# Stage 2 attention loop: new placement of the sum-of-squares matmul on TensorE and of the table-building steps around the variance step on VectorE

A Trainium2 kernel in raw Bass, reviewed for correctness before it was run.

## The reference

~~~python
import numpy as np
import jax
import jax.numpy as jnp
def _softmax(x, axis=-1):
    return jax.nn.softmax(x, axis=axis)
def _gelu(x):
    return jax.nn.gelu(x, approximate=True)
def _silu(x):
    return jax.nn.silu(x)
def _sigmoid(x):
    return jax.nn.sigmoid(x)
def _layernorm(x, axis=-1, eps=1e-05):
    m = jnp.mean(x, axis=axis, keepdims=True)
    v = jnp.var(x, axis=axis, keepdims=True)
    return (x - m) / jnp.sqrt(v + eps)
def _scatter_add(tgt, idx, src, axis=0):
    return tgt.at[idx].add(src)
def _segment_sum(src, seg, n):
    return jax.ops.segment_sum(src, seg, n)
kernel_name = 'mk_adaln_attn_ffn_d1_seqx_r8_b8c92d'
def setup_inputs(seed: int=0):
    np.random.seed(seed)
    _w = jnp.asarray
    def _rec_inputs():
        import jax
        import jax.numpy as jnp
        _rk = jax.random.key(seed)
        x = -0.000125 + 0.9999 * jax.random.normal(jax.random.fold_in(_rk, 1), (128, 32, 512), jnp.float32)
        _lenS = 32 - jax.random.randint(jax.random.fold_in(_rk, 7), (128,), 0, max(1, 32 // 4) + 1, jnp.int32)
        _lenS2 = 32 - jax.random.randint(jax.random.fold_in(_rk, 8), (128,), 0, max(1, 32 // 4) + 1, jnp.int32)
        cond_128 = 0.0061147 + 1.02565 * jax.random.normal(jax.random.fold_in(_rk, 11), (128, 128), jnp.float32)
        fside_S_0 = -0.022604 + 0.987366 * jax.random.normal(jax.random.fold_in(_rk, 12), (32,), jnp.float32)
        return (x, cond_128, fside_S_0)
    x, cond_128, fside_S_0 = _rec_inputs()
    def _L0_cond_setup():
        import jax, jax.numpy as jnp
        import numpy as np
        K = 8
        T = 1.0
        D_EMBD = 128
        IN_C = 32
        OUT_C = 32
        BS = 32
        H = 512
        HID = 128
        key = jax.random.key(seed)
        ks = jax.random.split(key, 10)
        s = lambda fan_in: 1.0 / np.sqrt(fan_in)
        return {'x': jax.random.normal(ks[0], (BS, IN_C, H), dtype=jnp.float32), 'embedding': jax.random.normal(ks[1], (BS, D_EMBD), dtype=jnp.float32), 'W0': jax.random.normal(ks[2], (D_EMBD, HID), dtype=jnp.float32) * s(D_EMBD), 'b0': jnp.zeros((HID,), dtype=jnp.float32), 'W1': jax.random.normal(ks[3], (HID, HID), dtype=jnp.float32) * s(HID), 'b1': jnp.zeros((HID,), dtype=jnp.float32), 'W2': jax.random.normal(ks[4], (HID, K), dtype=jnp.float32) * s(HID), 'b2': jnp.zeros((K,), dtype=jnp.float32), 'weight': jax.random.normal(ks[5], (K, OUT_C, IN_C, 1), dtype=jnp.float32) * s(IN_C), 'bias_k': jax.random.normal(ks[6], (K, OUT_C), dtype=jnp.float32) * 0.1}
    _L0_cond_all = _L0_cond_setup()
    _L0_cond_in = {k: v for k, v in _L0_cond_all.items() if k in ('W0', 'b0', 'W1', 'b1', 'W2', 'b2', 'weight', 'bias_k')}
    del _L0_cond_all
    def _L0_attn_setup():
        import jax, jax.numpy as jnp
        import numpy as np
        from jax import lax
        H = 64
        P = 64
        N = 128
        G = 8
        K = 4
        D_MODEL = 512
        I = H * P
        GN = G * N
        CONV_DIM = I + 2 * GN
        PROJ = I + CONV_DIM + H
        EPS = 1e-05
        GROUP_SIZE = I // G
        def _reference_tuple_inner(hidden_states, in_proj_w, conv_weight, conv_bias, dt_bias, A_log, D, norm_weight, out_proj_w):
            B, L, _ = hidden_states.shape
            proj = jnp.einsum('bld,pd->blp', hidden_states, in_proj_w)
            gate = proj[..., :I]
            hbc = proj[..., I:I + CONV_DIM]
            dt = proj[..., -H:]
            pad = jnp.pad(hbc, ((0, 0), (K - 1, 0), (0, 0)))
            conv = conv_bias
            for k in range(K):
                conv = conv + pad[:, k:k + L, :] * conv_weight[:, k]
            xBC = jax.nn.silu(conv)
            x = xBC[..., :I].reshape(B, L, H, P)
            Bm = xBC[..., I:I + GN].reshape(B, L, G, N)
            Cm = xBC[..., I + GN:].reshape(B, L, G, N)
            hpg = H // G
            B_h = jnp.repeat(Bm, hpg, axis=2)
            C_h = jnp.repeat(Cm, hpg, axis=2)
            dt_p = jax.nn.softplus(dt + dt_bias)
            A = -jnp.exp(A_log)
            dA = jnp.exp(dt_p * A)
            dtx = dt_p[..., None] * x
            def step(state, inp):
                dA_t, dtx_t, B_t, C_t = inp
                state = state * dA_t[..., None, None] + dtx_t[..., None] * B_t[:, :, None, :]
                y_t = jnp.einsum('bhpn,bhn->bhp', state, C_t)
                return (state, y_t)
            xs = (jnp.moveaxis(dA, 1, 0), jnp.moveaxis(dtx, 1, 0), jnp.moveaxis(B_h, 1, 0), jnp.moveaxis(C_h, 1, 0))
            state0 = jnp.zeros((B, H, P, N), jnp.float32)
            final_state, ys = lax.scan(step, state0, xs)
            y = jnp.moveaxis(ys, 0, 1) + x * D[None, None, :, None]
            y = y.reshape(B, L, I)
            yg = y.reshape(B, L, G, GROUP_SIZE)
            var = jnp.mean(yg * yg, axis=-1, keepdims=True)
            yn = (yg * lax.rsqrt(var + EPS)).reshape(B, L, I) * norm_weight
            yn = yn * jax.nn.silu(gate)
            out = jnp.einsum('bli,di->bld', yn, out_proj_w)
            conv_state_new = jnp.moveaxis(hbc[:, L - (K - 1):, :], 1, 2)
            return (out, conv_state_new, final_state)
        key = jax.random.key(seed)
        ks = jax.random.split(key, 6)
        B, L = (2, 256)
        s = 0.02
        return {'hidden_states': jax.random.normal(ks[0], (B, L, D_MODEL), jnp.float32), 'in_proj_w': jax.random.normal(ks[1], (PROJ, D_MODEL), jnp.float32) * s, 'conv_weight': jax.random.normal(ks[2], (CONV_DIM, K), jnp.float32) * s, 'conv_bias': jnp.zeros((CONV_DIM,), jnp.float32), 'dt_bias': jnp.ones((H,), jnp.float32), 'A_log': jnp.log(jnp.arange(1, H + 1, dtype=jnp.float32)), 'D': jnp.ones((H,), jnp.float32), 'norm_weight': jnp.ones((I,), jnp.float32), 'out_proj_w': jax.random.normal(ks[3], (D_MODEL, I), jnp.float32) * s}
    _L0_attn_all = _L0_attn_setup()
    _L0_attn_in = {k: v for k, v in _L0_attn_all.items() if k in ('in_proj_w', 'conv_weight', 'conv_bias', 'dt_bias', 'A_log', 'D', 'norm_weight', 'out_proj_w')}
    del _L0_attn_all
    def _L0_cond2_setup():
        import jax, jax.numpy as jnp
        import numpy as np
        from jax import lax
        N, C_IN, L = (32, 32, 512)
        C_OUT, K, GROUPS = (32, 9, 4)
        C_DIM, PAD, STRIDE = (128, 4, 1)
        key = jax.random.key(seed)
        k1, k2, k3, k4, k5 = jax.random.split(key, 5)
        x = jax.random.normal(k1, (N, C_IN, L), dtype=jnp.float32)
        c = jax.random.normal(k2, (N, C_DIM), dtype=jnp.float32)
        weight = jax.random.normal(k3, (C_OUT, C_IN // GROUPS, K), dtype=jnp.float32)
        c_weight = jax.random.normal(k4, (C_OUT, C_DIM), dtype=jnp.float32)
        bias = jax.random.normal(k5, (C_OUT,), dtype=jnp.float32)
        return {'x': x, 'c': c, 'weight': weight, 'c_weight': c_weight, 'bias': bias}
    _L0_cond2_all = _L0_cond2_setup()
    _L0_cond2_in = {k: v for k, v in _L0_cond2_all.items() if k in ('weight', 'c_weight')}
    del _L0_cond2_all
    def _L0_ffn_setup():
        import jax, jax.numpy as jnp
        import numpy as np
        B_L, B_H = (4, 8)
        LIN_SLOPE, LIN_INTER, EST_T = (1.0, 0.0, 64.0)
        BATCH, SEQ, IN_F, OUT_F = (4, 256, 512, 512)
        MAX_BITS = 8
        def dequant_kbit(qweight, lut, bit):
            O, I32 = (qweight.shape[1], qweight.shape[2])
            shifts = jnp.arange(32, dtype=jnp.int32)
            idx = jnp.zeros((O, I32 * 32), dtype=jnp.int32)
            for p in range(bit):
                bits = (qweight[p][:, :, None] >> shifts & 1).reshape(O, I32 * 32)
                idx = idx | bits << p
            return jnp.take_along_axis(lut, idx, axis=1)
        key = jax.random.key(seed)
        k = jax.random.split(key, 5)
        x = jax.random.normal(k[0], (BATCH, SEQ, IN_F), dtype=jnp.float32)
        qweight = jax.random.randint(k[1], (MAX_BITS, OUT_F, IN_F // 32), 0, 2147483647, dtype=jnp.int32)
        lut4 = jax.random.normal(k[2], (OUT_F, 2 ** B_L), dtype=jnp.float32) * 0.02
        lut8 = jax.random.normal(k[3], (OUT_F, 2 ** B_H), dtype=jnp.float32) * 0.02
        bias = jax.random.normal(k[4], (OUT_F,), dtype=jnp.float32) * 0.01
        return {'x': x, 'qweight': qweight, 'lut4': lut4, 'lut8': lut8, 'bias': bias}
    _L0_ffn_all = _L0_ffn_setup()
    _L0_ffn_in = {k: v for k, v in _L0_ffn_all.items() if k in ('qweight', 'lut4', 'lut8', 'bias')}
    del _L0_ffn_all
    return {'x': x, 'cond_128': cond_128, 'fside_S_0': fside_S_0, 'L0_cond_W0': _L0_cond_in['W0'], 'L0_cond_b0': _L0_cond_in['b0'], 'L0_cond_W1': _L0_cond_in['W1'], 'L0_cond_b1': _L0_cond_in['b1'], 'L0_cond_W2': _L0_cond_in['W2'], 'L0_cond_b2': _L0_cond_in['b2'], 'L0_cond_weight': _L0_cond_in['weight'], 'L0_cond_bias_k': _L0_cond_in['bias_k'], 'L0_attn_in_proj_w': _L0_attn_in['in_proj_w'], 'L0_attn_conv_weight': _L0_attn_in['conv_weight'], 'L0_attn_conv_bias': _L0_attn_in['conv_bias'], 'L0_attn_dt_bias': _L0_attn_in['dt_bias'], 'L0_attn_A_log': _L0_attn_in['A_log'], 'L0_attn_D': _L0_attn_in['D'], 'L0_attn_norm_weight': _L0_attn_in['norm_weight'], 'L0_attn_out_proj_w': _L0_attn_in['out_proj_w'], 'L0_cond2_weight': _L0_cond2_in['weight'], 'L0_cond2_c_weight': _L0_cond2_in['c_weight'], 'L0_ffn_qweight': _L0_ffn_in['qweight'], 'L0_ffn_lut4': _L0_ffn_in['lut4'], 'L0_ffn_lut8': _L0_ffn_in['lut8'], 'L0_ffn_bias': _L0_ffn_in['bias']}
def reference(x, cond_128, fside_S_0, L0_cond_W0, L0_cond_b0, L0_cond_W1, L0_cond_b1, L0_cond_W2, L0_cond_b2, L0_cond_weight, L0_cond_bias_k, L0_attn_in_proj_w, L0_attn_conv_weight, L0_attn_conv_bias, L0_attn_dt_bias, L0_attn_A_log, L0_attn_D, L0_attn_norm_weight, L0_attn_out_proj_w, L0_cond2_weight, L0_cond2_c_weight, L0_ffn_qweight, L0_ffn_lut4, L0_ffn_lut8, L0_ffn_bias):
    import jax
    import jax.numpy as jnp
    def _L0_cond_ref(x, embedding, W0, b0, W1, b1, W2, b2, weight, bias_k):
        import jax, jax.numpy as jnp
        import numpy as np
        K = 8
        T = 1.0
        D_EMBD = 128
        IN_C = 32
        OUT_C = 32
        BS = 32
        H = 512
        HID = 128
        h = jax.nn.gelu(embedding @ W0 + b0, approximate=False)
        h = jax.nn.gelu(h @ W1 + b1, approximate=False)
        att = jax.nn.softmax((h @ W2 + b2) / T, axis=-1)
        agg_w = jnp.einsum('bk,koi->boi', att, weight[..., 0])
        agg_b = att @ bias_k
        out = jnp.einsum('boi,bih->boh', agg_w, x) + agg_b[:, :, None]
        return out
    def _L0_attn_ref(hidden_states, in_proj_w, conv_weight, conv_bias, dt_bias, A_log, D, norm_weight, out_proj_w):
        import jax, jax.numpy as jnp
        import numpy as np
        from jax import lax
        H = 64
        P = 64
        N = 128
        G = 8
        K = 4
        D_MODEL = 512
        I = H * P
        GN = G * N
        CONV_DIM = I + 2 * GN
        PROJ = I + CONV_DIM + H
        EPS = 1e-05
        GROUP_SIZE = I // G
        def _reference_tuple_inner(hidden_states, in_proj_w, conv_weight, conv_bias, dt_bias, A_log, D, norm_weight, out_proj_w):
            B, L, _ = hidden_states.shape
            proj = jnp.einsum('bld,pd->blp', hidden_states, in_proj_w)
            gate = proj[..., :I]
            hbc = proj[..., I:I + CONV_DIM]
            dt = proj[..., -H:]
            pad = jnp.pad(hbc, ((0, 0), (K - 1, 0), (0, 0)))
            conv = conv_bias
            for k in range(K):
                conv = conv + pad[:, k:k + L, :] * conv_weight[:, k]
            xBC = jax.nn.silu(conv)
            x = xBC[..., :I].reshape(B, L, H, P)
            Bm = xBC[..., I:I + GN].reshape(B, L, G, N)
            Cm = xBC[..., I + GN:].reshape(B, L, G, N)
            hpg = H // G
            B_h = jnp.repeat(Bm, hpg, axis=2)
            C_h = jnp.repeat(Cm, hpg, axis=2)
            dt_p = jax.nn.softplus(dt + dt_bias)
            A = -jnp.exp(A_log)
            dA = jnp.exp(dt_p * A)
            dtx = dt_p[..., None] * x
            def step(state, inp):
                dA_t, dtx_t, B_t, C_t = inp
                state = state * dA_t[..., None, None] + dtx_t[..., None] * B_t[:, :, None, :]
                y_t = jnp.einsum('bhpn,bhn->bhp', state, C_t)
                return (state, y_t)
            xs = (jnp.moveaxis(dA, 1, 0), jnp.moveaxis(dtx, 1, 0), jnp.moveaxis(B_h, 1, 0), jnp.moveaxis(C_h, 1, 0))
            state0 = jnp.zeros((B, H, P, N), jnp.float32)
            final_state, ys = lax.scan(step, state0, xs)
            y = jnp.moveaxis(ys, 0, 1) + x * D[None, None, :, None]
            y = y.reshape(B, L, I)
            yg = y.reshape(B, L, G, GROUP_SIZE)
            var = jnp.mean(yg * yg, axis=-1, keepdims=True)
            yn = (yg * lax.rsqrt(var + EPS)).reshape(B, L, I) * norm_weight
            yn = yn * jax.nn.silu(gate)
            out = jnp.einsum('bli,di->bld', yn, out_proj_w)
            conv_state_new = jnp.moveaxis(hbc[:, L - (K - 1):, :], 1, 2)
            return (out, conv_state_new, final_state)
        return _reference_tuple_inner(hidden_states, in_proj_w, conv_weight, conv_bias, dt_bias, A_log, D, norm_weight, out_proj_w)[0]
    def _L0_cond2_ref(x, c, weight, c_weight, bias):
        import jax, jax.numpy as jnp
        import numpy as np
        from jax import lax
        N, C_IN, L = (32, 32, 512)
        C_OUT, K, GROUPS = (32, 9, 4)
        C_DIM, PAD, STRIDE = (128, 4, 1)
        out = lax.conv_general_dilated(x, weight, window_strides=(STRIDE,), padding=[(PAD, PAD)], dimension_numbers=('NCH', 'OIH', 'NCH'), feature_group_count=GROUPS)
        ctx = jnp.einsum('nd,od->no', c, c_weight)
        out = out + ctx[:, :, None] + bias[None, :, None]
        return out
    def _L0_ffn_ref(x, qweight, lut4, lut8, bias):
        import jax, jax.numpy as jnp
        import numpy as np
        B_L, B_H = (4, 8)
        LIN_SLOPE, LIN_INTER, EST_T = (1.0, 0.0, 64.0)
        BATCH, SEQ, IN_F, OUT_F = (4, 256, 512, 512)
        MAX_BITS = 8
        def dequant_kbit(qweight, lut, bit):
            O, I32 = (qweight.shape[1], qweight.shape[2])
            shifts = jnp.arange(32, dtype=jnp.int32)
            idx = jnp.zeros((O, I32 * 32), dtype=jnp.int32)
            for p in range(bit):
                bits = (qweight[p][:, :, None] >> shifts & 1).reshape(O, I32 * 32)
                idx = idx | bits << p
            return jnp.take_along_axis(lut, idx, axis=1)
        e = jnp.linalg.norm(x, axis=-1) * LIN_SLOPE + LIN_INTER
        mask = e > EST_T
        w_l = dequant_kbit(qweight, lut4, B_L)
        w_h = dequant_kbit(qweight, lut8, B_H)
        y_l = jnp.einsum('bsi,oi->bso', x, w_l)
        y_h = jnp.einsum('bsi,oi->bso', x, w_h)
        y = jnp.where(mask[..., None], y_h, y_l) + bias
        return y
    x = x + _L0_attn_ref(_L0_cond_ref(x, cond_128, L0_cond_W0, L0_cond_b0, L0_cond_W1, L0_cond_b1, L0_cond_W2, L0_cond_b2, L0_cond_weight, L0_cond_bias_k), L0_attn_in_proj_w, L0_attn_conv_weight, L0_attn_conv_bias, L0_attn_dt_bias, L0_attn_A_log, L0_attn_D, L0_attn_norm_weight, L0_attn_out_proj_w)
    x = x + _L0_ffn_ref(_L0_cond2_ref(x, cond_128, L0_cond2_weight, L0_cond2_c_weight, fside_S_0), L0_ffn_qweight, L0_ffn_lut4, L0_ffn_lut8, L0_ffn_bias)
    return x
_drawn_inputs = setup_inputs
def setup_inputs(seed=0):
    import zlib
    import numpy as np
    out = dict(_drawn_inputs(seed))
    spreads = {'L0_cond_b0': (0.0, 0.8),
     'L0_cond_b1': (0.0, 0.8),
     'L0_cond_b2': (0.0, 2.0),
     'L0_attn_conv_bias': (0.0, 0.1),
     'L0_attn_dt_bias': (1.0, 0.6),
     'L0_attn_D': (1.0, 0.6),
     'L0_attn_norm_weight': (1.0, 0.6)}
    factors = {'L0_cond_W0': 4.013,
     'L0_cond_W1': 3.731,
     'L0_cond_W2': 3.563,
     'L0_cond_bias_k': 8.0,
     'L0_attn_conv_weight': 8.0,
     'L0_attn_A_log': 64.0,
     'L0_ffn_bias': 63.846}
    for name, (base, spread) in spreads.items():
        noise = np.random.default_rng([zlib.crc32(name.encode()), seed]).standard_normal(out[name].shape)
        drawn = base * np.exp(spread * noise) if base else spread * noise
        out[name] = jnp.asarray(drawn.astype(out[name].dtype))
    for name, factor in factors.items():
        out[name] = (out[name] * factor).astype(out[name].dtype)
    return out
~~~

## The kernel before

This version passed the check below.

Parts that the change does not touch are left out, as marked.

~~~python
from contextlib import ExitStack
import concourse.bass as bass
from concourse import mybir
F32 = mybir.dt.float32
F32R = mybir.dt.float32r
I32 = mybir.dt.int32
U8 = mybir.dt.uint8
ALU = mybir.AluOpType
ACT = mybir.ActivationFunctionType
AX = mybir.AxisListType
ds = bass.ds
P = 128
NB, L, DM = 128, 32, 512
TOK = NB * L
BLK = 512
NBLK = TOK // BLK
TT = BLK // P
BT = P // L
KC = DM // P
H, HP, NS, G = 64, 64, 128, 8
INNER = H * HP
GN = G * NS
CONV = INNER + 2 * GN
HG = H // G
GI = INNER // G
CT = GI // P
TAPS = 4
EPS = 1e-5
NEXP = 8
NCODE = 256
OT = DM // P
NIT = G * NBLK
NW4, NW8 = 15, 17
NLOW = 16
KW = 9
R = 4
NQ = (KW - 1 + R - 1) // R + 1
MW = P + NQ - 1
CG = 8
NSQ = 2
NCBQ = KW * R
MASK_T2 = 64.0 * 64.0 * (1.0 + 2.0 ** -23)
DECAY_FLOOR = -200.0
LOGA_CAP = 85.0
PASSES = ((0, 0), (0, 1), (1, 0))
NCV = 2 + CT
NPJ_ALL = NCV + CT
NWC = NCV + CT + KC
SEGB = TT * HG * L // 512
NSTAGE = 4
PREP = 8
NLD, NLD2 = 10, 4
TOP = 163808
LINE = 512
RAW_AT = TOP - 4 * (TOK + 2 * TT * DM)
WT_BYTES = 4 * NPJ_ALL * 2 * DM
HT_BYTES = 4 * 2 * KC * BLK
# ... lines 58 to 60 left out
CTX_AT = X2_AT + 4 * TT * DM
BIAS_AT = CTX_AT + 4 * TOK
PROJ_BANK = (0, 1, 2, 0, 1, 2, 0, 1, 2, 0)
# ... lines 64 to 77 left out
def stage1(nc, a, sh):
    with ExitStack() as ctx:
        def sb(name, shape, dt=F32):
            return ctx.enter_context(nc.sbuf_tensor(name, shape, dt))
        def sem(name):
            return ctx.enter_context(nc.semaphore(name))
# ... lines 84 to 122 left out
        p_mlp = ctx.enter_context(nc.psum_tensor("p_mlp", [P, 512], F32))
        p_agg = sh.p_cv
        p_wdt = ctx.enter_context(nc.psum_tensor("p_wdt", [P, 512], F32))
        p_h = [ctx.enter_context(nc.psum_tensor(f"p_h{u}", [P, 512], F32)) for u in range(2)] + p_agg
        p_dt = [ctx.enter_context(nc.psum_tensor(f"p_dt{u}", [P, 512], F32)) for u in range(2)]
# ... lines 128 to 156 left out
        with nc.Block() as block:
# ... lines 158 to 206 left out
            def _(pool):
# ... lines 208 to 218 left out
                pool.iota(sh.code_no[:, :], pattern=[[1, NLOW]], base=0, channel_multiplier=0,
                          allow_small_or_imprecise_dtypes=True).then_inc(s_const, 1)
                pool.memset(sh.mask_cb[:, :], 1.0).then_inc(s_const, 1)
                pool.memset(sh.mask_gt[:, :], 1.0).then_inc(s_const, 1)
# ... lines 223 to 233 left out
                pool.memset(sh.neg_half[:, :], -0.5).then_inc(s_const, 1)
                pool.memset(sh.ones[:, :], 1.0).then_inc(s_const, 1)
                pool.memset(byte_ones[:, :], 1).then_inc(s_const, 1)
            @block.tensor
            def _(pe):
# ... lines 239 to 242 left out
                pe.wait_ge(s_dve, 2)
                pe.matmul(p_mlp[:, 256:256 + NB], w0[:, :], cond_t[:, :], start=True, stop=True).then_inc(s_pe, 1)
                pe.matmul(p_h[0][:, 0:L], cond_t[:, :], cw_t[:, :], start=True, stop=True).then_inc(s_pe, 1)
                pe.wait_ge(s_act, 1)
                pe.matmul(p_mlp[:, 384:384 + NB], w1[:, :], h1[:, :], start=True, stop=True).then_inc(s_pe, 1)
                pe.wait_ge(s_act, 2)
                pe.matmul(p_mlp[:, 192:192 + NEXP], h2[:, :], w2[:, :], start=True, stop=True).then_inc(s_pe, 1)
                pe.wait_ge(s_dve, 6)
                pe.transpose(p_agg[0][0:NEXP, 0:NB], att[:, :], sh.ident[:, :]).then_inc(s_pe, 1)
                pe.wait_ge(s_dve, 7)
                for u in range(2):
                    pe.matmul(p_agg[u][:, :], att_t[:, :], experts[:, u * 512:(u + 1) * 512], start=True, stop=True)
                pe.matmul(p_mlp[:, 208:208 + L], att_t[:, :], bias_k[:, :], start=True, stop=True).then_inc(s_pe, 1)
                pe.wait_ge(s_ld2, 16 * NLD2)
                for k in range(KC):
# ... lines 258 to 267 left out
                def pair_of_blocks(jj, first):
                    def mix_chunk(u, k):
                        j = 2 * jj + u
                        pe.wait_ge(s_lo, KC * j + k + 1)
                        for t in range(TT):
                            pe.matmul(p_h[k][:, t * P:(t + 1) * P], xb[u][:, t, k * P:(k + 1) * P],
                                      mix[:, ds(TT * j + t, 1), :].rearrange("p o n -> p (o n)"),
                                      start=(t == 0), stop=False, skip_group_check=True)
                        pe.matmul(p_h[k][:, :], ones_row[:, :], aggb_row[:, ds(BLK * j, BLK)],
                                  start=False, stop=True, skip_group_check=True).then_inc(s_hp, 1)
                    def dt_block(u):
                        j = 2 * jj + u
# ... lines 280 to 298 left out
                    if not first:
                        turn_dt(2 * jj - 1, 1)
                pair_of_blocks(0, True)
                for jj in range(1, NBLK // 2):
                    pair_of_blocks(jj, False)
# ... lines 304 to 306 left out
            def _(act):
# ... lines 308 to 346 left out
                for b in (1, 2, 3):
                    act.activation(sh.low_bits[:, b, :, :].rearrange("p t (w k s) -> p t w k s", s=8, k=4), by_position(bits[:, b, :, :]),
                                   ACT.Copy).then_inc(s_plane, 1)
                high_pair(0, True)
                with act.Fori(1, NBLK // 2) as jj:
                    high_pair(jj, False)
# ... lines 353 to 357 left out
            def _(dve):
                bit_words = bits[:, :, :, :].rearrange("p n t i -> p (n t i)").bitcast(I32)
                WORDS = OT * DM // 4
# ... lines 361 to 375 left out
                dve.wait_ge(s_dve, 3)
                dve.tensor_reduce(nmax[:, :], logit[:, :], axis=AX.X, op=ALU.max, negate=True).then_inc(s_dve, 1)
                dve.wait_ge(s_act, 3)
                dve.reciprocal(erec[:, :], esum[:, :]).then_inc(s_dve, 1)
# ... lines 380 to 437 left out
                def low_pair(jj):
                    def pair(n, dst, done=0):
                        if NW4 * jj + done:
                            dve.wait_ge(s_w4, NW4 * jj + done)
                        dve.tensor_scalar(dst.bitcast(I32), sh.mask0[:, jj, :], lut4[:, jj, 2 * n + 1:2 * n + 2].bitcast(I32),
                                          lut4[:, jj, 2 * n:2 * n + 1].bitcast(I32), ALU.bitwise_and, ALU.bitwise_xor).then_inc(s_w4, 1)
                    def join(b, dst, src, done):
                        dve.wait_ge(s_w4, NW4 * jj + done)
                        dve.copy_predicated(dst, sh.low_bits[:, b, jj, :], src).then_inc(s_w4, 1)
                    def low_part(u, k):
                        dve.wait_ge(s_hi, KC * (2 * jj + u) + k + 1)
                        dve.tensor_tensor(ht[u][:, 1, k, :], p_h[k][:, :], ht[u][:, 0, k, :].bitcast(F32), ALU.subtract).then_inc(s_lo, 1)
                    la, (lb, lc, ld) = w4[:, jj, :], [x[:, :] for x in leaf]
                    low_part(0, 0)
                    if jj > 1:
                        keep_dt(2 * jj - 3)
                    pair(0, la)
                    pair(1, lb)
                    low_part(0, 1)
                    pair(2, lc)
                    join(1, la, lb, 2)
                    low_part(0, 2)
                    pair(3, ld)
                    pair(4, lb, 4)
                    low_part(0, 3)
                    join(1, lc, ld, 5)
                    pair(5, ld, 7)
                    if jj:
                        softplus(2 * jj - 1, 1)
                    join(2, la, lc, 7)
                    low_part(1, 0)
                    pair(6, lc, 9)
                    join(1, lb, ld, 8)
                    low_part(1, 1)
                    pair(7, ld, 11)
                    low_part(1, 2)
                    if jj:
                        keep_dt(2 * jj - 2)
                    join(1, lc, ld, 12)
                    low_part(1, 3)
                    join(2, lb, lc, 13)
                    softplus(2 * jj, 0)
                    join(3, la, lb, 14)
                for jj in range(NBLK // 2):
                    low_pair(jj)
# ... lines 483 to 489 left out
def stage2(nc, a, sh):
    with ExitStack() as ctx:
        def sb(name, shape, dt=F32):
            return ctx.enter_context(nc.sbuf_tensor(name, shape, dt))
        def sem(name):
            return ctx.enter_context(nc.semaphore(name))
# ... lines 496 to 521 left out
        bank = sh.p_cv + [ctx.enter_context(nc.psum_tensor(f"bank{n}", [P, 512], F32)) for n in range(2, 8)]
        XT, SEG, CB, YB, OUT, SSQ, NEXT = (3, 4, 5, 7), (5, 7), 6, (6, 7), (2, 3, 4, 5), 6, (0, 1)
# ... lines 524 to 553 left out
        s_yp = sem("s2_yp")
        s_y = sem("s2_y")
        s_u = sem("s2_u")
        s_uhi = sem("s2_uhi")
        s_ulo = sem("s2_ulo")
        s_sq = sem("s2_sq")
        s_sqsum = sem("s2_sqsum")
        s_ssq = sem("s2_ssq")
        s_rv = sem("s2_rv")
        s_r = sem("s2_r")
# ... lines 564 to 567 left out
        NCP, NDP = 6, 3
        NPJ = NCV + CT
        with nc.Block() as block:
# ... lines 571 to 583 left out
            def _(sp):
# ... lines 585 to 658 left out
                for j in range(NBLK):
                    step(0, j, False, first=True)
                with sp.Fori(1, G - 1) as g:
                    for j in range(NBLK):
                        step(g, j, False)
                for j in range(NBLK):
                    step(G - 1, j, True)
                sp.wait_ge(s_nst, 32 * NBLK * (G - 1) + 32)
            @block.gpsimd
# ... lines 668 to 700 left out
            def _(pe):
                pe.sem_inc(s_seg, SEGB)
                for n in range(NWC):
# ... lines 704 to 706 left out
                    for k in range(KC):
                        ins = pe.transpose(bank[n % PREP][:, k * P:(k + 1) * P], sh.raw[:, n, k * P:(k + 1) * P], sh.ident[:, :])
                    ins.then_inc(s_wps, 1)
                pe.wait_ge(s_wlo, NWC)
                def attend(g, j, prepare):
                    it = NBLK * g + j
                    def project(n):
                        pe.wait_ge(s_wt[n], 16 * g + 16)
                        pb = bank[PROJ_BANK[n]]
                        for q, (l, rr) in enumerate(PASSES):
                            for k in range(KC):
# ... lines 718 to 720 left out
                    def turn_x(t):
                        for c in range(CT):
                            ins = pe.transpose(bank[XT[t]][:, c * P:(c + 1) * P], xc[:, 2 + c, t * P:(t + 1) * P], sh.ident[:, :])
                        ins.then_inc(s_xt, 1)
                    def scan(c):
                        for t in range(TT):
                            if c == 0:
                                pe.wait_ge(s_dtx, TT * it + t + 1)
                            for u in range(2):
                                h = 2 * c + u
                                ins = pe.matmul(bank[YB[c % 2]][u * HP:(u + 1) * HP, t * P:(t + 1) * P], dtx[:, t, h * HP:(h + 1) * HP],
                                                m[:, h, t, :], start=True, stop=True)
                        ins.then_inc(s_yp, 1)
                    pe.wait_ge(s_ht, 16 * it + 16)
# ... lines 735 to 737 left out
                        elif n == 2:
                            pe.wait_ge(s_acc, TT * it + 1)
                        elif n >= 3:
                            pe.wait_ge(s_conv, NCV * it + n - 2)
                        project(n)
                    pe.wait_ge(s_silu, NCV * it + 2)
                    pe.wait_ge(s_rv, it + 1)
                    pe.wait_ge(s_y, CT * it + CT)
                    for t in range(TT):
                        ins = pe.matmul(bank[CB][:, t * P:(t + 1) * P], xc[:, 0, t * P:(t + 1) * P], xc[:, 1, t * P:(t + 1) * P],
                                        start=True, stop=True)
                    ins.then_inc(s_cb, 1)
                    pe.wait_ge(s_segr, 2 * it + 4)
                    pe.wait_ge(s_acc, TT * it + TT)
                    for q in range(SEGB):
                        for half in range(2):
                            ins = pe.matmul(bank[SEG[q]][:, :], sh.mask_gtr[:, :],
                                            segr[:, half, q * 2 * HG:(q + 1) * 2 * HG, :].rearrange("p h l -> p (h l)"),
                                            start=(half == 0), stop=(half == 1))
                        ins.then_inc(s_seg, 1)
                    for c in range(CT - 1):
                        pe.wait_ge(s_conv, NCV * it + 4 + c)
                        project(NCV + c)
                    pe.wait_ge(s_silu, NCV * it + NCV)
                    pe.wait_ge(s_exp, SEGB * it + SEGB)
                    for t in range(TT):
                        turn_x(t)
                    for u in range(2 if prepare else 0):
                        pe.wait_ge(s_raw[u], 16 * it + 16)
                        pe.wait_ge(s_z, CT * it + CT + 1 + u)
                        for k in range(KC):
                            ins = pe.transpose(bank[NEXT[u]][:, k * P:(k + 1) * P], stage[u][:, k * P:(k + 1) * P], sh.ident[:, :])
                        ins.then_inc(s_nps, 1)
                    pe.wait_ge(s_cbm, it + 1)
                    scan(0)
                    pe.wait_ge(s_exp, SEGB * it + SEGB)
                    scan(1)
                    pe.wait_ge(s_z, CT * it + CT + 1)
                    if prepare:
                        pe.wait_ge(s_nlo, 2 * it + 1)
                    project(NCV + 3)
                    for c in (2, 3):
                        pe.wait_ge(s_y, CT * it + CT + c - 1)
                        scan(c)
                    pe.wait_ge(s_z, CT * it + CT + 3)
                    if prepare:
                        pe.wait_ge(s_nlo, 2 * it + 2)
                    pe.wait_ge(s_dtx, TT * it + TT)
                    pe.wait_ge(s_wot, 16 * KC * g + 16 * KC)
                    for c in range(CT):
                        if c == CT - 1:
                            pe.wait_ge(s_y, CT * it + CT + 3)
                            pe.wait_ge(s_sqsum, (CT - 1) * (it + 1))
                            for t in range(TT):
                                ins = pe.matmul(bank[SSQ][:, t * NSQ:(t + 1) * NSQ], y[:, 0, t * P:(t + 1) * P], sh.ones[:, 0:NSQ],
                                                start=True, stop=True)
                            ins.then_inc(s_ssq, 1)
                        pe.wait_ge(s_ulo, CT * it + c + 1)
                        for t in range(TT):
                            for q, (l, rr) in enumerate(PASSES):
                                ins = pe.matmul(bank[OUT[t]][:, :], gy[:, c, l, t * P:(t + 1) * P], wot[:, rr, c, :],
                                                start=(c == 0 and q == 0), stop=(c == CT - 1 and q == 2))
                            if c == CT - 1:
                                ins.then_inc(s_out, 1)
                with pe.Fori(0, G - 1) as g:
                    with pe.Fori(0, NBLK) as j:
                        attend(g, j, True)
                with pe.Fori(0, NBLK) as j:
                    attend(G - 1, j, False)
                pe.wait_ge(s_z, CT * NIT + CT)
                pe.wait_ge(sh.s_cbq, NCBQ)
                pe.wait_ge(sh.s_halo, 2)
                pe.wait_ge(sh.s_x2p[0][0], 16 * R)
                for t in range(2):
                    conv2(pe, bank[t], sh.x2p0, sh.cbq, t).then_inc(sh.s_cv, 1)
            @block.scalar
            def _(act):
                act.sem_inc(s_z, CT)
                for n in range(NWC):
                    act.wait_ge(s_wps, n + 1)
                    if n < NPJ:
                        act.activation(wt[:, n, 0, :, :].rearrange("p k c -> p (k c)"), bank[n % PREP][:, :], ACT.Copy).then_inc(s_whi, 1)
                    else:
                        k = n - NPJ
                        act.activation(wot[:, 0, :, k * P:(k + 1) * P], bank[n % PREP][:, :].rearrange("p (c d) -> p c d", c=CT),
                                       ACT.Copy).then_inc(s_whi, 1)
                def attend(g, j, prepare):
                    it = NBLK * g + j
                    def silu(n):
                        act.wait_ge(s_conv, NCV * it + n + 1)
                        act.activation(xc[:, n, :], xc[:, n, :], ACT.Silu).then_inc(s_silu, 1)
                    def gate(c):
                        act.wait_ge(s_proj, NPJ * it + NCV + c + 1)
                        act.wait_ge(s_acc, TT * it + TT)
                        act.activation(z[:, c, :], bank[PROJ_BANK[NCV + c]][:, :], ACT.Silu).then_inc(s_z, 1)
                    def high(c):
                        act.wait_ge(s_u, CT * it + c + 1)
                        act.activation(gy[:, c, 0, :], z[:, c, :], ACT.Copy).then_inc(s_uhi, 1)
                        act.activation(y[:, c, :], y[:, c, :], ACT.Square).then_inc(s_sq, 1)
                    act.activation(warm[:, :], sh.ones[:, 0:1], ACT.Silu)
                    for n in range(NCV):
                        act.wait_ge(s_proj, NPJ * it + n + 1)
                        if n == 0:
                            act.wait_ge(s_cvp, 16 * NCP * g + 16 * NCP)
                        act.activation(xc[:, n, :], bank[PROJ_BANK[n]][:, :], ACT.Identity, bias=cvb[:, n:n + 1],
                                       scale=cvw[:, n, TAPS - 1:TAPS]).then_inc(s_tap, 1)
                        if 0 < n < NCV - 1:
                            silu(n - 1)
                    for q in range(SEGB):
                        act.wait_ge(s_seg, SEGB * it + SEGB + q + 1)
                        act.activation(decay[:, 2 * q:2 * q + 2, :, :].rearrange("p t h l -> p (t h l)"),
                                       bank[SEG[q]][:, :], ACT.Exp).then_inc(s_exp, 1)
                    silu(NCV - 2)
                    silu(NCV - 1)
                    gate(0)
                    gate(1)
                    gate(2)
                    for u in range(2 if prepare else 0):
                        act.wait_ge(s_nps, 2 * it + u + 1)
                        act.wait_ge(s_nst, 32 * it + 32)
                        act.activation(wnext[:, u, 0, :], bank[NEXT[u]][:, :], ACT.Copy).then_inc(s_nhi, 1)
                    high(0)
                    high(1)
# ... lines 861 to 863 left out
                with act.Fori(0, G - 1) as g:
                    with act.Fori(0, NBLK) as j:
                        attend(g, j, True)
                with act.Fori(0, NBLK) as j:
                    attend(G - 1, j, False)
            @block.vector
            def _(dve):
                dve.sem_inc(s_y, CT)
                dve.sem_inc(s_acc, TT)
                dve.sem_inc(s_rv, 1)
                for n in range(NWC):
                    dve.wait_ge(s_whi, n + 1)
                    if n < NPJ:
                        dve.tensor_tensor(wt[:, n, 1, :, :].rearrange("p k c -> p (k c)"), bank[n % PREP][:, :],
                                          wt[:, n, 0, :, :].rearrange("p k c -> p (k c)").bitcast(F32), ALU.subtract).then_inc(s_wlo, 1)
                    else:
                        k = n - NPJ
                        dve.tensor_tensor(wot[:, 1, :, k * P:(k + 1) * P], bank[n % PREP][:, :].rearrange("p (c d) -> p c d", c=CT),
                                          wot[:, 0, :, k * P:(k + 1) * P].bitcast(F32), ALU.subtract).then_inc(s_wlo, 1)
                lut8 = sh.lut8[:, :, :].rearrange("p t c -> p (t c)").bitcast(I32)
                la, lb, lc, ld = (x[:, :] for x in leaf)
                dve.sem_inc(s_w8, 1)
                def attend(wt_tile, gl, j, prepare, first=False):
                    g = G // OT * wt_tile + gl
                    it = NBLK * g + j
                    def w8_step(done):
                        dve.wait_ge(s_w8, NW8 * it + done + 1)
                    def pair(n, dst, done):
                        w8_step(done)
                        dve.tensor_scalar(dst.bitcast(I32), sh.mask0[:, wt_tile, :], lut8[:, ds(NLOW * it + 2 * n + 1, 1)],
                                          lut8[:, ds(NLOW * it + 2 * n, 1)], ALU.bitwise_and, ALU.bitwise_xor).then_inc(s_w8, 1)
                    def join(b, dst, src, done=None):
                        if done is not None:
                            w8_step(done)
                            dve.sem_inc(s_w8go, 1)
                        dve.copy_predicated(dst, sh.low_bits[:, b, wt_tile, :], src).then_inc(s_w8, 1)
                    def find_here(done):
                        w8_step(done)
                        dve.tensor_scalar(here[:, :], sh.hi[:, wt_tile, :], sh.code_no[:, ds(NBLK * gl + j, 1)], None,
                                          ALU.is_equal).then_inc(s_w8, 1)
# ... lines 904 to 913 left out
                    def spread_cb():
                        dve.wait_ge(s_cb, it + 1)
                        dve.tensor_tensor(cbm[:, :, :], bank[CB][:, :].rearrange("p (t n) -> p t n", t=TT),
                                          sh.mask_cb[:, :].unsqueeze(1).to_broadcast([P, TT, P]), ALU.mult).then_inc(s_cbm, 1)
                    for n in range(NCV):
# ... lines 919 to 921 left out
                        for k in range(1, TAPS):
                            src = bank[PROJ_BANK[n]][:, :].rearrange("p (b l) -> p b l", l=L)[:, :, 0:L - k]
                            dst = xc[:, n, :].rearrange("p (b l) -> p b l", l=L)[:, :, k:L]
                            ins = dve.scalar_tensor_tensor(dst, src, cvw[:, n, TAPS - 1 - k:TAPS - k], dst, ALU.mult, ALU.add)
# ... lines 926 to 929 left out
                        if n == 2:
                            pair(0, la, 0)
                        elif n == 3:
                            pair(1, lb, 0)
                        elif n == 4:
                            pair(2, lc, 0)
                        elif n == 5:
                            pair(3, ld, 0)
                            find_here(0)
                    def scan_matrix(t):
                        dve.wait_ge(s_exp, SEGB * it + t // 2 + 1)
                        dve.tensor_tensor(m[:, :, t, :].rearrange("p h (c l) -> p h c l", l=L),
                                          cbm[:, t, :].rearrange("p (c l) -> p c l", l=L).unsqueeze(1).to_broadcast([P, HG, BT, L]),
                                          decay[:, t, :, :].unsqueeze(2).to_broadcast([P, HG, BT, L]), ALU.mult)
                    def times_dt(t):
                        dve.wait_ge(s_xt, TT * it + t + 1)
                        dve.tensor_tensor(dtx[:, t, :].rearrange("p (h c) -> p h c", h=HG),
                                          bank[XT[t]][:, :].rearrange("p (h c) -> p h c", h=HG),
                                          sh.dt[:, ds(TT * j + t, 1), ds(HG * g, HG)].rearrange("p o h -> p (o h)").unsqueeze(2).to_broadcast([P, HG, HP]),
                                          ALU.mult).then_inc(s_dtx, 1)
                    dve.wait_ge(s_cbm, it + 1)
                    for t in range(TT):
                        scan_matrix(t)
                    for t in range(TT):
                        times_dt(t)
                    for u in range(2 if prepare else 0):
                        dve.wait_ge(s_nhi, 2 * it + u + 1)
                        dve.tensor_tensor(wnext[:, u, 1, :], bank[NEXT[u]][:, :], wnext[:, u, 0, :].bitcast(F32),
                                          ALU.subtract).then_inc(s_nlo, 1)
                    def low(c):
                        dve.wait_ge(s_uhi, CT * it + c + 1)
                        dve.tensor_tensor(gy[:, c, 1, :], z[:, c, :], gy[:, c, 0, :].bitcast(F32), ALU.subtract).then_inc(s_ulo, 1)
                    for c in range(CT):
                        dve.wait_ge(s_yp, CT * it + c + 1)
                        if c == 0:
                            dve.wait_ge(s_dnp, 16 * NDP * g + 16 * NDP)
                        dve.scalar_tensor_tensor(y[:, c, :], xc[:, 2 + c, :], dsk[:, c:c + 1], bank[YB[c % 2]][:, :],
                                                 ALU.mult, ALU.add).then_inc(s_y, 1)
                        dve.wait_ge(s_z, CT * it + CT + c + 1)
                        dve.wait_ge(s_y, CT * it + CT + c + 1)
                        dve.scalar_tensor_tensor(z[:, c, :], z[:, c, :], nw[:, c:c + 1], y[:, c, :], ALU.mult, ALU.mult).then_inc(s_u, 1)
                        if c > 0:
                            low(c - 1)
                    def add_squares(c, done):
                        dve.wait_ge(s_sq, CT * it + c + 1)
                        if c > 1:
                            dve.wait_ge(s_sqsum, (CT - 1) * it + c - 1)
                        w8_step(done)
                        dve.tensor_tensor(y[:, 0, :], y[:, 0, :], y[:, c, :], ALU.add).then_inc(s_sqsum, 1)
                    add_squares(1, 5)
                    low(CT - 1)
                    join(1, la, lb)
                    add_squares(2, 6)
                    join(1, lc, ld)
                    add_squares(3, 7)
                    pair(4, lb, 6)
                    pair(5, ld, 7)
                    join(2, la, lc)
                    join(1, lb, ld, 9)
                    pair(6, lc, 10)
                    pair(7, ld, 11)
                    dve.wait_ge(s_ssq, it + 1)
                    w8_step(13)
                    dve.tensor_scalar(rv[:, :], bank[SSQ][:, 0:TT * NSQ].rearrange("p (t n) -> p t n", t=TT)[:, :, 0], 1.0 / GI, EPS,
                                      ALU.mult, ALU.add).then_inc(s_rv, 1)
                    join(1, lc, ld)
                    join(2, lb, lc, 14)
                    join(3, la, lb, 15)
                    w8_step(16)
                    dve.sem_inc(s_w8go, 1)
                    dve.copy_predicated(sh.w8[:, wt_tile, :], here[:, :], la).then_inc(s_w8, 1)
                    dve.wait_ge(s_r, it + 1)
                    if not first:
                        dve.wait_ge(s_accin, 16 * (it - NBLK) + 16)
                    for t in range(TT):
                        dve.wait_ge(s_out, TT * it + t + 1)
                        if first:
                            dve.wait_ge(s_xin[t], 16 * it + 16)
                            dve.scalar_tensor_tensor(acc[:, t, :].rearrange("p (r m) -> p r m", r=R),
                                                     bank[OUT[t]][:, :].rearrange("p (r m) -> p r m", r=R), r[:, t:t + 1],
                                                     z[:, t, :].rearrange("p (m r) -> p r m", r=R), ALU.mult, ALU.add).then_inc(s_acc, 1)
                        else:
                            dve.scalar_tensor_tensor(acc[:, t, :], bank[OUT[t]][:, :], r[:, t:t + 1], acc[:, t, :],
                                                     ALU.mult, ALU.add).then_inc(s_acc, 1)
                with dve.Fori(0, NBLK) as j:
                    attend(0, 0, j, True, first=True)
                with dve.Fori(0, NBLK) as j:
                    attend(0, 1, j, True)
                for wt_tile in range(1, OT):
                    with dve.Fori(0, G // OT - (wt_tile == OT - 1)) as gl:
                        with dve.Fori(0, NBLK) as j:
                            attend(wt_tile, gl, j, True)
                with dve.Fori(0, NBLK) as j:
                    attend(OT - 1, G // OT - 1, j, False)
def conv2(pe, out, phases, cbq, t):
    for b in range(BT):
        for q in range(NQ):
            ins = pe.matmul(out[:, b * P:(b + 1) * P], phases[:, BT * t + b, q:q + P], cbq[:, q, :, :].rearrange("p r o -> p (r o)"),
                            start=(q == 0), stop=(q == NQ - 1))
    return ins
def stage3(nc, a, sh, out):
    with ExitStack() as ctx:
        def sb(name, shape, dt=F32):
            return ctx.enter_context(nc.sbuf_tensor(name, shape, dt))
        def sem(name):
            return ctx.enter_context(nc.semaphore(name))
        w4, ctxb, bias, cbq = sh.w4_nat, sh.ctx_all, sh.bias, sh.cbq
        wq_at = next_place(nc)
        wq = sb("wq", [P, 2, 2, R, DM], F32R)
        x2 = [sh.x2_0, sb("x2_1", [P, TT, R, P])]
        x2p = [sh.x2p0, sb("x2p1", [P, BLK // L, MW])]
        xb = sb("x2b", [P, TT, DM])
        x3 = [sb(f"x3_{u}", [P, R, P]) for u in range(2)]
        sq = [sb(f"sq{u}", [P, R, P]) for u in range(2)]
        sqs = [sb(f"sqs{u}", [P, P]) for u in range(2)]
        hot = sb("hot", [P, TT])
        cold = sb("cold", [P, TT])
        same_line(nc, sb, "gap_x3t", wq_at)
# ... lines 1048 to 1050 left out
        p_ss = [ctx.enter_context(nc.psum_tensor(f"p_ss{u}", [P, 512], F32)) for u in range(2)]
        p_y = [[ctx.enter_context(nc.psum_tensor(f"p_y{u}{q}", [P, 512], F32)) for q in range(2)] for u in range(2)]
        p_tr = p_y[1] + p_ss + p_y[1] + [p_ss[1], p_y[0][1]]
        READ_OUT = (0, 0, 0, 0, 1, 2, 4, 0)
# ... lines 1055 to 1065 left out
        s_x3lo = sem("s3_x3lo")
        s_y = sem("s3_y")
        s_half = sem("s3_half")
        s_fin = sem("s3_fin")
        s_out = [sem(f"s3_out{u}") for u in range(2)]
        NJJ = NBLK // 2
        TILES = [(u, t) for u in range(2) for t in range(TT)]
# ... lines 1073 to 1078 left out
        with nc.Block() as block:
# ... lines 1080 to 1141 left out
            def _(pe):
                pe.sem_inc(s_y, TT)
                n = 0
                pe.wait_ge(s_w, 16)
# ... lines 1146 to 1159 left out
                def squares(jj, u, t):
                    pe.wait_ge(s_sqs, no(jj, u, t) + 3)
                    pe.wait_ge(s_hot, 2 * no(jj, u, t) + 2)
                    pe.matmul(p_ss[t % 2][:, 0:NSQ], sqs[t % 2][:, :], sh.ones[:, 0:NSQ], start=True, stop=True).then_inc(s_ss, 1)
                def ffn(jj, u, t):
                    pe.wait_ge(s_x3lo, no(jj, u, t) + 3)
                    pe.wait_ge(s_fin, no(jj, u, t) + 3)
                    for q in range(2):
                        pe.wait_ge(s_wlo, R * q + R)
                        for n, (l, rr) in enumerate(PASSES):
                            for r in range(R):
                                ins = pe.matmul(p_y[t % 2][q][:, :], x3t[:, l, t, r, :], wq[:, q, rr, r, :],
                                                start=(n == 0 and r == 0), stop=(n == 2 and r == R - 1))
                    ins.then_inc(s_y, 1)
                pe.wait_ge(s_halo, 4)
                with pe.Fori(0, NJJ - 1) as jj:
# ... lines 1176 to 1185 left out
            def _(act):
# ... lines 1187 to 1190 left out
                def tile(j, t):
                    act.wait_ge(s_x3, TT * j + t + 3)
                    act.wait_ge(s_y, TT * j + t + 1)
                    act.activation(x3t[:, 0, t, :, :], x3[t % 2][:, :, :], ACT.Copy).then_inc(s_x3hi, 1)
                    act.wait_ge(s_sqs, TT * j + t + 1)
# ... lines 1196 to 1206 left out
            def _(dve):
# ... lines 1208 to 1233 left out
                def finish(jj, u, t):
                    dve.wait_ge(s_y, no(jj, u, t) + 1 + TT)
                    dve.wait_ge(s_xb, no(jj, u, t) + 1)
                    dve.wait_ge(s_hot, 2 * no(jj, u, t) + 6)
# ... lines 1238 to 1262 left out
def build(nc, a, out):
    sh = Shared()
    with ExitStack() as ctx:
        def sb(name, shape, dt=F32):
            return ctx.enter_context(nc.sbuf_tensor(name, shape, dt))
        ctx.enter_context(nc.allow_non_contiguous_dma(reason="parameters laid out by channel, a few KB"))
        sh.ident = sb("ident", [P, P])
        sh.ones = sb("ones", [P, P])
        sh.w8 = sb("w8", [P, OT, DM])
        sh.cbn = sb("cbn", [P, CG, KW])
        sh.cbq = sb("cbq", [P, NQ, R, L])
        sh.gmask = sb("gmask", [P, P])
        def sem(name):
            return ctx.enter_context(nc.semaphore(name))
# ... lines 1277 to 1286 left out
        sh.p_cv = [ctx.enter_context(nc.psum_tensor(f"p_cv{u}", [P, 512], F32)) for u in range(2)]
# ... lines 1288 to 1308 left out
        def sb2(name, shape, dt=F32):
            return attn.enter_context(nc.sbuf_tensor(name, shape, dt))
# ... lines 1311 to 1323 left out
        sh.h_d = nc.dram_tensor("h_d", (NBLK, P, 2 * KC * BLK), F32).ap()
        sh.acc_d = nc.dram_tensor("acc_d", (TOK, DM), F32).ap()
        sh.agg_d = nc.dram_tensor("agg_d", (NB, L, L), F32).ap()
        sh.aggb_d = nc.dram_tensor("aggb_d", (2, NB, L), F32).ap()
        sh.ctxb_d = nc.dram_tensor("ctxb_d", (NB, L), F32).ap()
        sh.wt_d = nc.dram_tensor("wt_d", (G, NWC, P, 2 * KC * P), F32).ap()
        sh.w4_d = nc.dram_tensor("w4_d", (P, OT * DM), F32).ap()
# ... lines 1331 to 1334 left out
_INS = ["x", "cond_128", "fside_S_0", "L0_cond_W0", "L0_cond_b0", "L0_cond_W1", "L0_cond_b1", "L0_cond_W2", "L0_cond_b2",
# ... lines 1336 to 1338 left out
def kernel(**inputs):
# ... lines 1340 to 1344 left out
    for name in _INS:
        v = np.ascontiguousarray(inputs[name])
        arrays[f"in_{name}"] = v
        aps[name] = nc.dram_tensor(f"in_{name}", v.shape, mybir.dt.from_np(v.dtype), kind="ExternalInput").ap()
    out = nc.dram_tensor("out_0", (NB, L, DM), F32, kind="ExternalOutput").ap()
# ... lines 1350 to 1353 left out
~~~

## The change

The sum-of-squares matmul into `bank[SSQ]` moves behind the output-projection matmuls, so TensorE no longer pauses for `s_sqsum` before the last chunk of the projection. VectorE fills the longer wait for `s_ssq` by running two of the remaining 8-bit table joins first. It then computes `rv`, does the last join, and selects into `sh.w8`. The arithmetic and the number of increments per trip stay as they were.

~~~diff
--- before.py
+++ after.py
@@ -784,22 +784,21 @@
                         pe.wait_ge(s_nlo, 2 * it + 2)
                     pe.wait_ge(s_dtx, TT * it + TT)
                     pe.wait_ge(s_wot, 16 * KC * g + 16 * KC)
                     for c in range(CT):
-                        if c == CT - 1:
-                            pe.wait_ge(s_y, CT * it + CT + 3)
-                            pe.wait_ge(s_sqsum, (CT - 1) * (it + 1))
-                            for t in range(TT):
-                                ins = pe.matmul(bank[SSQ][:, t * NSQ:(t + 1) * NSQ], y[:, 0, t * P:(t + 1) * P], sh.ones[:, 0:NSQ],
-                                                start=True, stop=True)
-                            ins.then_inc(s_ssq, 1)
                         pe.wait_ge(s_ulo, CT * it + c + 1)
                         for t in range(TT):
                             for q, (l, rr) in enumerate(PASSES):
                                 ins = pe.matmul(bank[OUT[t]][:, :], gy[:, c, l, t * P:(t + 1) * P], wot[:, rr, c, :],
                                                 start=(c == 0 and q == 0), stop=(c == CT - 1 and q == 2))
                             if c == CT - 1:
                                 ins.then_inc(s_out, 1)
+                    pe.wait_ge(s_y, CT * it + CT + 3)
+                    pe.wait_ge(s_sqsum, (CT - 1) * (it + 1))
+                    for t in range(TT):
+                        ins = pe.matmul(bank[SSQ][:, t * NSQ:(t + 1) * NSQ], y[:, 0, t * P:(t + 1) * P], sh.ones[:, 0:NSQ],
+                                        start=True, stop=True)
+                    ins.then_inc(s_ssq, 1)
                 with pe.Fori(0, G - 1) as g:
                     with pe.Fori(0, NBLK) as j:
                         attend(g, j, True)
                 with pe.Fori(0, NBLK) as j:
@@ -987,15 +986,15 @@
                     join(2, la, lc)
                     join(1, lb, ld, 9)
                     pair(6, lc, 10)
                     pair(7, ld, 11)
+                    join(1, lc, ld, 12)
+                    join(2, lb, lc, 13)
                     dve.wait_ge(s_ssq, it + 1)
-                    w8_step(13)
+                    w8_step(15)
                     dve.tensor_scalar(rv[:, :], bank[SSQ][:, 0:TT * NSQ].rearrange("p (t n) -> p t n", t=TT)[:, :, 0], 1.0 / GI, EPS,
                                       ALU.mult, ALU.add).then_inc(s_rv, 1)
-                    join(1, lc, ld)
-                    join(2, lb, lc, 14)
-                    join(3, la, lb, 15)
+                    join(3, la, lb)
                     w8_step(16)
                     dve.sem_inc(s_w8go, 1)
                     dve.copy_predicated(sh.w8[:, wt_tile, :], here[:, :], la).then_inc(s_w8, 1)
                     dve.wait_ge(s_r, it + 1)
~~~

## The check

The check is the build for the chip, then a run in the instruction-level simulator with its race detector on. The run must end, and the outputs must be finite and agree with the reference within bounds. The ways it can end:

A. it passes
B. a data race: two accesses to the same memory (SBUF, PSUM or DRAM) that nothing orders, a PSUM bank conflict among them
C. a semaphore race: a wait that different increments can meet, or an increment or clear that is not ordered with a wait and can change what the wait sees
D. deadlock or hang: instructions wait on each other for ever, whether the build finds the cycle, the simulator stops, or the run times out
E. NaN or inf turns up in an output or on the way
F. wrong values: finite, but they differ from the reference by more than the check allows
G. a read of memory that was never written or still holds another tile's data, or an access out of bounds
H. the build refuses the kernel: no space, an operand or instruction that the hardware rules do not allow, or a check of the builder such as low-precision accumulation
I. the chip stops the program with an error

## The review, before the run

**TensorE order.** The SSQ matmul now follows all OUT matmuls. Its waits are unchanged: `s_y >= CT*it + CT + 3` and `s_sqsum >= (CT-1)*(it+1)`.
- OUT uses banks 2 to 5 and SSQ uses bank 6, so the two do not overlap.
- Bank 6 last held `scan(2)` output. The `s_y` wait covers VectorE's read of it.
- The next trip's CB matmul into bank 6 waits `s_rv >= it + 1`, which the VectorE read of SSQ satisfies through the initial `sem_inc`.
- `y[:, 0]` is rewritten only after VectorE has passed `s_ssq`. Safe.

**Deadlock.** The OUT matmuls need `s_ulo`, raised by `low(c)`, and `low(CT - 1)` precedes the joins. SSQ needs three `add_squares`, which also come earlier in VectorE's stream. VectorE then waits `s_ssq`, `s_r` and `s_out`, none of which needs later VectorE work of the same trip. No cycle is visible.

**Counts of `s_w8` and `s_w8go`.** `s_w8` starts at 1, and `w8_step(done)` waits for `17*it + done + 1`, meaning exactly `done` finished operations of this trip. There are 8 pairs, `find_here`, 7 joins and the final select, which makes 17 and matches `NW8`. `s_w8go` still gets four increments per trip, now at 9, 12, 13 and 16 instead of 9, 14, 15 and 16. Its waiters, if any, are in omitted lines.

**Order of the leaves.** The operations of one trip number as follows:
- 1 to 4: pairs 0 to 3. 5: `find_here`.
- 6: `join(1, la, lb)`. 7: `join(1, lc, ld)`.
- 8: `pair(4, lb, 6)`. 9: `pair(5, ld, 7)`. 10: `join(2, la, lc)`. 11: `join(1, lb, ld, 9)`.
- 12: `pair(6, lc, 10)`. 13: `pair(7, ld, 11)`.
- 14: `join(1, lc, ld, 12)`. 15: `join(2, lb, lc, 13)`. 16: `join(3, la, lb)`. 17: the select.

Operation 14 reads `ld`, which operation 13 writes immediately before it. Its wait is `17*it + 13`, which operation 12 already meets. Nothing else stands between the two, so the read of `ld` is not ordered after its write. The earlier version had `w8_step(13)` on the `rv` step for this.

Operation 15 reads `lc`, which operation 14 writes. Its wait of 13 is met by operation 13, where the earlier version used 14. This is a second read-after-write with no order.

The values 12 and 13 are right in stage 1's `low_pair`, where the same joins follow 12 and 13 finished steps. Stage 2 has `find_here` as an additional counted step, so its numbers are one higher.

Program order on VectorE does not close this gap. The Trainium skill's VectorE perf-modes page measures that a later Vector instruction can read stale data from the one just before it when no semaphore stands between them. This kernel waits on VectorE's own semaphores for such pairs elsewhere, as in `dve.wait_ge(s_cbm, it + 1)` before `scan_matrix`, and the race detector looks for exactly this.

**Remaining steps.** `w8_step(15)` before `rv` covers operation 15, so `join(3, la, lb)` is ordered, and `la` came from operation 10. `w8_step(16)` covers the select. The next trip's `pair(0, la, 0)` waits for all 17. Safe.

**Shapes, space, numerics.** No buffer, access pattern or dtype changes. If the instructions ran strictly in order, the values would be the same as before.

The least trusted place is the pair `join(1, lc, ld, 12)` and `join(2, lb, lc, 13)`. It should be reported on the first trip of stage 2.

Chances: A 3%, B 91%, C 2%, D 1%, E 0.5%, F 1.5%, G 0.5%, H 0.5%, I 0%.

Forecast: B

## The result

The version failed with a data race.

~~~text
RaceCondition: Single-core race (core 0)
READ(leaf8_1_57) without proper synchronization with prior op WRITE(leaf8_1_57) which is DVE instruction #224, but this READ is only synchronized with DVE instructions through #223.
Prior Instruction I-3302 : DVE TensorScalarPtr out=[dt.int32@leaf8_1_57_set:[[512, 128], [1, 512]]] in=[dt.int32@mask0_set:[[2048, 128], [1, 512]], dt.int32@lut8_set:R[DVE_tmp_3307][[1024, 128], [1, 1]], dt.int32@lut8_set:R[DVE_tmp_3313][[1024, 128], [1, 1]]] op0=AluOpType.bitwise_and reverse0=False op1=AluOpType.bitwise_xor reverse1=False apply_transpose=False is_tensor_scalar_addr=False is_scalar_tensor_tensor=False is_tensor_tensor_scan=False negate_second_output=False  update:S[s2_w8]++1
Current Instruction I-3319 : DVE CopyPredicated out=[dt.float32@leaf8_0_56_set:[[512, 128], [1, 512]]] in=[dt.uint8@low_bits_set+2048:[[8192, 128], [1, 512]], dt.float32@leaf8_1_57_set:[[512, 128], [1, 512]]]  update:S[s2_w8]++1
~~~

## The repair

A later version passed the same check. Against the failing version:

~~~diff
--- before.py
+++ after.py
@@ -981,20 +981,20 @@
                     add_squares(2, 6)
                     join(1, lc, ld)
                     add_squares(3, 7)
                     pair(4, lb, 6)
                     pair(5, ld, 7)
                     join(2, la, lc)
                     join(1, lb, ld, 9)
                     pair(6, lc, 10)
                     pair(7, ld, 11)
-                    join(1, lc, ld, 12)
-                    join(2, lb, lc, 13)
+                    join(1, lc, ld, 13)
+                    join(2, lb, lc, 14)
                     dve.wait_ge(s_ssq, it + 1)
                     w8_step(15)
                     dve.tensor_scalar(rv[:, :], bank[SSQ][:, 0:TT * NSQ].rearrange("p (t n) -> p t n", t=TT)[:, :, 0], 1.0 / GI, EPS,
                                       ALU.mult, ALU.add).then_inc(s_rv, 1)
                     join(3, la, lb)
                     w8_step(16)
                     dve.sem_inc(s_w8go, 1)
                     dve.copy_predicated(sh.w8[:, wt_tile, :], here[:, :], la).then_inc(s_w8, 1)
                     dve.wait_ge(s_r, it + 1)
~~~

## Why

**Fault.** These two lines of VectorE's `attend` cause it:

`join(1, lc, ld, 12)`
`join(2, lb, lc, 13)`

Given a `done`, `join` calls `w8_step(done)`, which waits for `s_w8 >= NW8 * it + done + 1`. The semaphore starts at 1 and each counted operation adds 1. A wait with `done` therefore covers exactly the first `done` operations of the trip.

The count in code order is:
- pairs 0 to 3 are operations 1 to 4, and `find_here` is 5;
- the next two joins are 6 and 7;
- `pair(4, lb, 6)` is 8, `pair(5, ld, 7)` is 9, `join(2, la, lc)` is 10 and `join(1, lb, ld, 9)` is 11;
- `pair(6, lc, 10)` is 12 and `pair(7, ld, 11)` is 13;
- the two lines above are 14 and 15.

Operation 14 reads `ld`, last written by operation 13. Its wait needs 17·it + 13, which is already reached when operation 12 ends. Operation 13 is left out.

**How the message fits.** The earlier instruction is a `TensorScalarPtr` with `bitwise_and` and `bitwise_xor`, which is the form `pair` issues. The later one is a `CopyPredicated` with mask offset 2048 in `low_bits`, which is `b = 1` at `wt_tile` 0. The write is DVE #224 and the read is synchronized through #223. `pair(6, ...)` directly precedes `pair(7, ...)`, so a wait that covers operation 12 and misses 13 gives that difference of one.

The lines that name the leaf buffers are left out. That `lc` is `leaf8_0_56` and `ld` is `leaf8_1_57` is inferred. The other joins with mask 1 have waits that cover their sources: `w8_step(5)` before operation 6, `w8_step(6)` before operation 7, and 9 for operation 11.

Operation 15 has the same fault one step later. It reads `lc`, which operation 14 writes, and waits only for 13. The output holds a single report, so no message shows it.

Before the change, `w8_step(13)` stood on the `rv` step ahead of `join(1, lc, ld)`, and `join(2, lb, lc, 14)` carried 14. The change moved the joins above that step and gave them the numbers 12 and 13. Those numbers are correct for the same joins in stage 1's `low_pair`. That sequence has no `find_here`, so both counts are one lower there.

**Repair.** The lines `join(1, lc, ld, 13)` and `join(2, lb, lc, 14)` make each join wait for the increment of its own producer. Both increments belong to VectorE instructions already issued, so neither wait can block for ever. This is a real cure: the increment is attached to the instruction that writes the data. The version with both numbers passed. A version with only the first raised was not run; by the same arithmetic it should stop at operation 15.

**Not involved.** The repair keeps the SSQ matmul behind the projection, the `s_ssq` wait, `w8_step(15)` before `rv`, the bare `join(3, la, lb)`, and four `s_w8go` increments per trip. Since it passed with all of these, none of them caused the failure.

**Not settled.** The message fixes `wt_tile` 0 through the unshifted `mask0` operand and the 2048 offset. Two loops share that tile, but by count DVE #224 is `pair(7, ld, 11)` on the first trip of the first one. Waiters on `s_w8go`, if any, are in omitted lines.

## On a chip

It could do harm: the Trainium skill's page "VectorE: DVE Perf Modes" measured that the DRAIN between two consecutive Vector instructions does not make a read-after-write safe, with stale columns seen at the tail of a tile just written. Here the code puts a semaphore wait that the end of operation 12 meets and a `sem_inc` between the two operations, and no other Vector operation, so stale words of `ld` could reach `sh.w8` as wrong weights. That page did not measure this pair, a whole-row `copy_predicated` after a whole-row `tensor_scalar`, so how often it would happen is not shown.

## The review in hindsight

The review named the letter, both lines and the reason. The deciding step was to number all 17 counted operations and set each wait beside the operation that last wrote its source: "Its wait is `17*it + 13`, which operation 12 already meets." The tool's #224 against #223 is that same gap of one. The comparison with stage 1, where the missing `find_here` makes the numbers one lower, shows why 12 and 13 look plausible.

One statement is borne out by the number in the message: "It should be reported on the first trip of stage 2." The mask offset fixes only `wt_tile` 0, which two loops share, but by count DVE #224 is `pair(7, ld, 11)` of the first trip. The second fault, at `join(2, lb, lc, 13)`, follows from the count and is corrected in the repair, but no message of its own appears.

## What to carry to other kernels

When steps guarded by a running count are moved, number every counted operation again and check that a wait ahead of each step includes the last writer of each operand. A wait removed from between two steps may have been the only order between their neighbours, even if it was written on an unrelated instruction. Counts that are right in a sister sequence need not carry over when one of the two has an additional counted step. Program order on VectorE does not replace the wait: the detector reported a reader placed directly after its writer.
